# A change to a kernel

A Trainium2 kernel in Tile. Each change is traced through the code before it is run; then its result is given, and at the end why.

## The inputs

From the reference program:

~~~python
kernel_name = 'mk_adaln_ffn_d2_seqx_r4_bd91c2'
~~~

The reference program's inputs, by name, type and shape:

~~~text
x: float32 [128, 64, 1024]
cond_128: float32 [128, 128]
fside_S_0: float32 [64]
L0_cond_W0: float32 [128, 128]
L0_cond_b0: float32 [128]
L0_cond_W1: float32 [128, 128]
L0_cond_b1: float32 [128]
L0_cond_W2: float32 [128, 8]
L0_cond_b2: float32 [8]
L0_cond_weight: float32 [8, 64, 64, 1]
L0_cond_bias_k: float32 [8, 64]
L0_ffn_W_base: float32 [1024, 1024]
L0_ffn_b_base: float32 [1024]
L0_ffn_W_gate: float32 [8, 1024]
L0_ffn_W_thr: float32 [1, 1024]
L0_ffn_b_thr: float32 [1]
L0_ffn_A: float32 [8, 16, 1024]
L0_ffn_B: float32 [8, 1024, 16]
L1_cond_weight: float32 [64, 16, 9]
L1_cond_c_weight: float32 [64, 128]
L1_ffn_gate_w: float32 [8, 1024]
L1_ffn_base_w: float32 [1024, 1024]
L1_ffn_base_b: float32 [1024]
L1_ffn_lora_A: float32 [8, 16, 1024]
L1_ffn_lora_B: float32 [8, 1024, 16]
~~~

## The kernel

This version passes the check below. Parts that the changes do not touch are left out, as marked.

~~~python
# ... lines 1 to 3 stand in the diff
from concourse import mybir
from concourse.masks import make_identity
# ... lines 6 to 11 stand in the diff
AX = mybir.AxisListType
PSUM = bass.MemoryType.PSUM
DRAM = bass.MemoryType.DRAM
P = 128
H = 1024
KC = H // P
KH = KC // 2
NBLK = 64
NSUP = NBLK // 2
E = 8
ER = 128
NG = ER + 10
CUT = {
# ... lines 25 to 27 left out
NR = 292
NCOL = 2 * 290 + 2 * 292
PIECE = 73
@with_exitstack
def two_layers(
    ctx: ExitStack,
    tc: tile.TileContext,
# ... lines 35 to 41 stand in the diff
    lb0: bass.AP,
    toep: bass.AP,
    w1a: bass.AP,
    w1b: bass.AP,
    bias1: bass.AP,
    lb1: bass.AP,
    out: bass.AP,
):
    nc = tc.nc
# ... lines 51 to 56 stand in the diff
    res = ctx.enter_context(tc.tile_pool(name="res", bufs=2))
    ps_m = ctx.enter_context(tc.tile_pool(name="ps_m", bufs=2, space=PSUM))
    ps_c = ctx.enter_context(tc.tile_pool(name="ps_c", bufs=6, space=PSUM))
    def psm(name):
# ... lines 61 to 85 stand in the diff
            (0, P), (P, 2 * P), (2 * P, 3 * P), (3 * P, 3 * P + E), (3 * P + E, 3 * P + E + 64),
            (3 * P + E + 64, 3 * P + E + 65), (3 * P + E + 65, 3 * P + E + 66),
# ... lines 88 to 94 stand in the diff
    nc.gpsimd.iota(iota, pattern=[[1, E]], base=0, channel_multiplier=0, allow_small_or_imprecise_dtypes=True)
    diag = const.tile([P, 8, P], F32, name="diag", tag="toep")
    nc.gpsimd.memset(diag[:, 0:4], 0.0)
    nbthr = const.tile([P, 1], F32, name="nbthr")
    nc.vector.tensor_scalar_mul(nbthr, bthr_sb, -1.0)
    def xtile(name, slot):
        return xin.tile([P, 8 * (P + 1)], F32, name=name, tag=f"x{slot}")
    def load_x(i):
        t = xtile(f"x_{i}", i // 2 % 2)
        nc.sync.dma_start(out=t[:, 0:H], in_=x[i])
        return t[:, 0:H]
    def split(t, raw, c):
        nc.scalar.copy(t[:, 0, c], raw)
        nc.vector.tensor_sub(t[:, 1, c], raw, t[:, 0, c].bitcast(F32))
    class Weights:
        SUMS = {5: (0, 1), 6: (3, 5), 7: (3, 0), 4: (2, 6)}
# ... lines 111 to 160 stand in the diff
            self.w = {
                (g, p): dram.tile([P, 2, KH * CUT[g][0]], F32, name=f"wd{g}{p}") for g in "ab" for p in (4, 5, 6, 7)
            }
            self.queue = []
            self.pair = 3
            self.steps = self.all()
        def slot(self, i, k=1):
            v = self.room[:, i * PIECE : (i + k) * PIECE]
            return v if k == 1 else v.rearrange("p (k c) -> p k c", k=k)
        def later(self, out, in_):
            self.queue.append((out, in_))
        def split(self, s, dst, c0, m):
            i = self.pair
            self.pair = 8 - i
            hi, lo = self.slot(i)[:, 0:m], self.slot(i + 1)[:, 0:m]
            nc.vector.tensor_copy(hi.bitcast(FR), s)
            nc.vector.tensor_sub(lo.bitcast(FR), s, hi)
            self.later(dst[:, :, c0 : c0 + m], self.slot(i, 2)[:, :, 0:m])
        def all(self):
            units = [(W, c) for W in (W1a, W1b) for c in range(0, KH * W.n, PIECE)]
            def load(i, u, q):
                if u < len(units):
                    W, c = units[u]
                    m = min(PIECE, KH * W.n - c)
                    self.later(self.slot(i)[:, 0:m], W.src[:, q, c : c + m])
            for i in range(3):
                load(i, 0, i)
            yield
            yield
            for u, (W, c) in enumerate(units):
                m = min(PIECE, KH * W.n - c)
                s0, s1, s2 = (self.slot(i)[:, 0:m] for i in range(3))
                nc.gpsimd.tensor_sub(s0, s1, s0)
                yield
                self.split(s0, self.w[W.g, 5], c, m)
                nc.gpsimd.tensor_sub(s1, s2, s1)
                nc.gpsimd.tensor_sub(s0, s2, s0)
                load(2, u, 3)
                yield
                self.split(s1, self.w[W.g, 7], c, m)
                load(1, u + 1, 1)
                yield
                self.split(s0, self.w[W.g, 6], c, m)
                nc.gpsimd.tensor_sub(s2, s2, s0)
                load(0, u + 1, 0)
                yield
                self.split(s2, self.w[W.g, 4], c, m)
                load(2, u + 1, 2)
                yield
        def step(self):
            for out_, in_ in self.queue:
# ... lines 212 to 219 stand in the diff
        nc.scalar.dma_start(out=t, in_=src.partition_broadcast(P))
        return t
    order = tc.manual_schedule()
    order.__enter__()
    def spin(name, n):
        t = psc(name)
        for _ in range(n):
            nc.tensor.matmul(t, lhsT=warm[:, 0:P], rhs=warm, start=True, stop=True)
    W0a = Weights(w0a, 0, "a")
# ... lines 229 to 312 stand in the diff
        def __init__(self, name):
            self.name = name
            self.op = {}
# ... lines 316 to 324 stand in the diff
            nc.scalar.copy(h, self.t[p])
            l = half.tile([P, KH, P], FR, name=f"l{p}_{self.name}", tag="l" + p)
            nc.vector.tensor_sub(l, self.t[p], h.bitcast(F32))
            self.op[p] = (h, l)
        def s1(self, eng=nc.gpsimd):
            self.new("S1")
            eng.tensor_add(self.t["S1"], self.t["A21"], self.t["A22"])
        def s2(self):
            self.t["S2"] = t = self.t["A11"]
            nc.vector.tensor_sub(t, self.t["S1"], t)
        def s3(self):
            self.t["S3"] = t = self.t["A21"]
            nc.vector.tensor_sub(t, self.t["A11"], t)
# ... lines 338 to 366 stand in the diff
        wt = w[p]
        for k in range(KH):
            for m, (lhs, rhs) in enumerate(((h, 0), (h, 1), (l, 0))):
                nc.tensor.matmul(
                    ps[:, 0:n], lhsT=lhs[:, k], rhs=wt[:, rhs, k],
                    start=first and k == 0 and m == 0, stop=k == KH - 1 and m == 2,
                    skip_group_check=not first,
                )
    class Nothing:
        def __getattr__(self, name):
            return lambda *_: None
    class Pair:
        def __init__(self, src, layer, Wa, Wb, B, gating):
            self.name = src.name
            self.src = src
            self.W, self.B = {"a": Wa, "b": Wb}, B
            self.gating = gating
            self.bank = {}
            self.r = {}
            self.hw = {}
# ... lines 387 to 392 left out
        def rtile(self, g, what, bufs=1):
# ... lines 394 to 398 left out
        def part(self, g, what):
            n = CUT[g][0]
            nc.vector.tensor_add(self.rtile(g, what), self.bank[g + "Y"][:, 0:n], self.r[g + "p1"][:, 0:n])
# ... lines 402 to 433 left out
        def moe(self, g, b):
            t, d = {"X": (0, 0), "Z": (0, 1), "V": (1, 0), "Y": (1, 1)}[b]
            n, _, off = CUT[g]
# ... lines 437 to 444 left out
        def add_resid(self, eng, dst, g, t, d, other=None):
# ... lines 446 to 453 left out
        def done(self, g, b):
# ... lines 455 to 457 left out
            if b == "X":
                self.rtile(g, "c11", 2)
                dst = self.r[g + "c11"]
                self.add_resid(nc.vector, dst, g, 0, 0, self.bank[g + "X"])
            else:
                dst = src = self.r[g + {"Z": "r1", "V": "r2", "Y": "p1"}[b]]
                if g + b == "bZ":
                    self.rtile(g, "c11", 2)
                    dst = self.r[g + "c11"]
                nc.vector.tensor_add(dst[:, o:m], self.bank[g + b][:, o:m], src[:, o:m])
            self.src.store(t, c0, c1, dst[:, o:m])
    def pieces(v, row, c0, c1):
        _, nrow, width = v.shape
# ... lines 471 to 485 left out
    def gate0(nm, g):
# ... lines 487 to 497 left out
        ad = small.tile([P, E], F32, name=f"ad_{nm}", tag="ad")
        nc.vector.tensor_scalar(ad, ex, er, th, ALU.mult, ALU.subtract)
        nc.vector.tensor_scalar_max(ad, ad, 0.0)
        ws = small.tile([P, 1], F32, name=f"ws_{nm}", tag="ws")
        nc.vector.tensor_reduce(ws, ad, AX.X, ALU.add)
        wz = small.tile([P, 1], F32, name=f"wz_{nm}", tag="wz")
        nc.vector.scalar_tensor_tensor(wz, ws, 0.0, ws, ALU.is_equal, ALU.add)
        nc.vector.reciprocal(wz, wz)
        w = small.tile([P, E], F32, name=f"w_{nm}", tag="wt")
        nc.vector.tensor_scalar(w, ad, wz, 2.0, ALU.mult, ALU.mult)
        return w
    class Source0(Tokens):
        def __init__(self, j):
            super().__init__(f"a{j}")
            self.rows = aggb
            self.j = j
            self.x = {}
            self.ab = {}
        def loads(self, after=None):
            for t in (1, 0):
                i = 2 * self.j + t
                self.x[t] = load_x(i)
            self.mixing()
# ... lines 521 to 529 stand in the diff
        def block(self, t, n):
            p = (("A11", "A12"), ("A21", "A22"))[t][n]
            self.new(p)
            m = psm(f"mx_{self.name}_{t}_{n}")
            xt = self.x[t]
            dg = diag[:, 2 * (self.j % 2) + t, :]
            for q in range(KH):
                k = KH * n + q
                nc.tensor.matmul(
                    m[:, q * P : (q + 1) * P], lhsT=xt[:, k * P : (k + 1) * P], rhs=dg, start=True, stop=True
                )
            nc.vector.tensor_add(
                self.t[p],
                m.rearrange("p (k c) -> p k c", k=KH),
                self.ab[t].unsqueeze(1).to_broadcast([P, KH, P]),
            )
        def plus(self, t):
            nc.gpsimd.tensor_add(self.x[t], self.x[t], bias0_sb)
# ... lines 548 to 556 left out
    def gate1(nm, g):
# ... lines 558 to 574 left out
        nc.vector.scalar_tensor_tensor(
            o2, iota, ix[:, 1:2], w2.to_broadcast([P, E]), ALU.is_equal, ALU.mult
        )
        w = small.tile([P, E], F32, name=f"w_{nm}", tag="wt")
        nc.vector.tensor_add(w, o1, o2)
        return w
    class Source1(Tokens):
        def __init__(self, j):
            super().__init__(f"b{j}")
            self.rows = ctxb
            self.j = j
            self.x = {}
            self.ab = {}
            self.r = {}
        def loads(self):
            for t in (1, 0):
                i = 2 * self.j + t
                xf = xtile(f"xc_{i}", 0)
                xc = xf.rearrange("p (s t) -> p s t", s=8)
                nc.gpsimd.memset(xc[0:64, :, 0:1], 0.0)
                nc.gpsimd.memset(xc[64:128, :, P : P + 1], 0.0)
                v = x1[i].rearrange("(g c) s t -> s c g t", c=16)
                for s in range(8):
# ... lines 598 to 603 stand in the diff
            for t in (0, 1):
                i = 2 * self.j + t
                r = xtile(f"xr_{i}", 1)
                rv = r[:, 0:H].rearrange("p (s t) -> p s t", s=8)
                nc.sync.dma_start(out=rv[:, 4:8], in_=x1[i][:, 0:4])
                nc.sync.dma_start(out=rv[:, 0:4], in_=x1[i][:, 4:8])
                self.r[t] = r[:, 0:H]
        def residual_plus(self):
            for t in (0, 1):
                nc.gpsimd.tensor_add(self.r[t], self.r[t], bias1_sb)
        def block(self, t, n):
            lo_, hi_ = (("A11", "A12"), ("A21", "A22"))[t]
            if n == 0:
                self.new(lo_)
                self.new(hi_)
            m = psm(f"cv_{self.name}_{t}_{n}")
            xc = self.x[t]
            for g in range(4):
                for j in range(2):
                    nc.tensor.matmul(
                        m[:, g * P : (g + 1) * P],
                        lhsT=xc[:, 4 * n + g, j : j + P],
                        rhs=toep_sb[:, g, j, :],
                        start=j == 0,
                        stop=j == 1,
                    )
            mv = m.rearrange("p (g q o) -> p g q o", g=4, q=8)
            bv = self.ab[t][:, 64 * n : 64 * n + 64].rearrange("p (g o) -> p g o", g=4).unsqueeze(2)
            for q0, p in ((0, lo_), (KH, hi_)):
                nc.vector.tensor_add(
                    self.t[p][:, :, 64 * n : 64 * n + 64].rearrange("p q (g o) -> p g q o", g=4),
                    mv[:, :, q0 : q0 + KH],
                    bv.to_broadcast([P, 4, KH, 16]),
                )
        def resid(self, t, c0, c1):
# ... lines 639 to 656 stand in the diff
        pr.prod("a", 6)
        pr.part("a", "r1")
        at("a6")
        pr.prod("a", 2)
        pr.gate(0)
        pr.src.residual_plus()
        at("a2")
        pr.prod("a", 7)
        pr.part("a", "r2")
        pr.rest("a")
        at("a7")
        pr.prod("a", 5)
        pr.both("a")
        at("a5")
        pr.prod("a", 4)
        pr.turn(0)
        pr.gate(1)
# ... lines 674 to 681 stand in the diff
        pr.prod("b", 4)
        nxt.block(1, 0)
        nxt.block(1, 1)
        nxt.load_ab(0)
        pr.turn(1)
        at("b4")
        pr.prod("b", 1)
        pr.keep("b")
        nxt.s1()
        nxt.parts("A22")
        for b in "VY":
            pr.moe("a", b)
            pr.done("a", b)
        at("b1")
        pr.prod("b", 6)
        pr.part("b", "r1")
        pr.rest("b")
        nxt.block(0, 0)
        nxt.block(0, 1)
        nxt.plus(1)
        at("b6")
        pr.prod("b", 2)
        nxt.parts("A11")
        nxt.s3()
        nxt.s2()
        at("b2")
        pr.prod("b", 7)
        pr.part("b", "r2")
        nxt.parts("S2")
        at("b7")
        pr.prod("b", 5)
        pr.both("b")
        nxt.plus(0)
        nxt.parts("A12")
        for b in "XV":
            pr.moe("b", b)
            pr.done("b", b)
        nxt.s4()
        at("b5")
        pr.prod("b", 3)
        nxt.parts("S3")
        for b in "YZ":
            pr.moe("b", b)
            pr.done("b", b)
        nxt.parts("S1")
        nxt.parts("S4")
# ... lines 728 to 872 stand in the diff
        src = nxt
    order.__exit__(None, None, None)
def _layout(a):
    import numpy as np
    f = {k: np.asarray(v) for k, v in a.items()}
    perm = np.arange(H).reshape(P, 8)[:, [4, 5, 6, 7, 0, 1, 2, 3]].T.reshape(-1)
    major = np.arange(H).reshape(P, 8).T.reshape(-1)
    def weights(base, low, gates, order, rows):
        bt = base.T[:, order]
        head = np.zeros((H, NG), np.float32)
        head[:, 0:ER] = low.reshape(ER, H).T
        n = ER
        for g in gates:
            head[:, n : n + g.shape[0]] = g.T
            n += g.shape[0]
        res = []
        for g in "ab":
            n, halves, _ = CUT[g]
            q = np.zeros((2, 2, P, KH, n), np.float32)
            for d, (o, c0, c1) in enumerate(halves):
                w = np.zeros((H, n), np.float32)
                if o:
# ... lines 895 to 904 stand in the diff
        for n, halves, off in CUT.values():
            for d, (o, c0, c1) in enumerate(halves):
                res[:, off + d * n + o : off + d * n + o + c1 - c0] = bt[:, c0:c1]
        return res
    w0 = weights(
        f["L0_ffn_W_base"], f["L0_ffn_A"], [f["L0_ffn_W_gate"], f["L0_ffn_W_thr"]], perm,
        lambda w: w.reshape(2, KH, P, -1).transpose(0, 2, 1, 3),
    )
    ident = np.arange(H)
    w1 = weights(
        f["L1_ffn_base_w"], f["L1_ffn_lora_A"], [f["L1_ffn_gate_w"]], ident,
        lambda w: w.reshape(P, 2, KH, -1).transpose(1, 0, 2, 3),
    )
    mw = f["L0_cond_weight"][..., 0]
    cw = f["L1_cond_weight"].reshape(4, 16, 16, 9)
    toep = np.zeros((8, 16, 4, 2, 8, 16), np.float32)
    for s in range(8):
        for j in range(2):
            for p in range(8):
                k = 8 * j + s - p
                if 0 <= k <= 8:
                    toep[s, :, :, j, p, :] = cw[:, :, :, k].transpose(2, 0, 1)
    d = {
        "x": f["x"].reshape(NBLK, P, H),
        "chain": np.concatenate(
            [
                f["cond_128"].T, f["L0_cond_W0"], f["L0_cond_W1"], f["L0_cond_W2"], f["L1_cond_c_weight"].T,
                f["L0_cond_b0"].reshape(P, 1), f["L0_cond_b1"].reshape(P, 1),
            ],
# ... lines 934 to 947 stand in the diff
    return {k: np.ascontiguousarray(v) for k, v in d.items()}
def kernel(**inputs):
    import concourse.bacc as bacc
    from concourse.bass_utils import run_bass_kernel_spmd as run
    nc = bacc.Bacc("TRN2", target_bir_lowering=False, num_devices=1)
    arrays, args = {}, []
    for name, a in _layout(inputs).items():
        arrays[f"in_{name}"] = a
        args.append(nc.dram_tensor(f"in_{name}", a.shape, mybir.dt.from_np(a.dtype), kind="ExternalInput").ap())
    args.append(nc.dram_tensor("out_0", (NBLK, P, H), F32, kind="ExternalOutput").ap())
    with tile.TileContext(nc) as tc:
        two_layers(tc, *args)
    r = run(nc, [arrays], core_ids=[0])
    return r.results[0]["out_0"].reshape(P, 64, H)
~~~

## The check

Each version is built for the chip and then run in the instruction-level simulator with its race detector on. The run must end, and the outputs must be finite and agree with the reference within bounds. A version can fail by a data race, a semaphore race, a deadlock, NaN or inf, wrong values, a read of memory that it has not written, or a refusal by the build. The simulator fills memory that was never written with NaN and refuses most reads of bytes that still belong to an earlier tile. Tile gives a tile its slot at its first write; tiles of one tag take their slots in the order in which the code first writes them, while other ready work may be reordered; a deadlock over slots is found when the kernel is built.

## Change 1, to the kernel above

~~~diff
--- before.py
+++ after.py
@@ -1,3 +1,4 @@
+import itertools
 from contextlib import ExitStack
 import concourse.bass as bass
 import concourse.tile as tile
@@ -6,6 +7,7 @@
 from concourse._compat import with_exitstack
 F32 = mybir.dt.float32
 FR = mybir.dt.float32r
+BF = mybir.dt.bfloat16
 U32 = mybir.dt.uint32
 AF = mybir.ActivationFunctionType
 ALU = mybir.AluOpType
@@ -35,7 +37,9 @@
     x: bass.AP,
     chain: bass.AP,
     rows: bass.AP,
-    mixwb: bass.AP,
+    mixi: bass.AP,
+    mixw: bass.AP,
+    mixb: bass.AP,
     w0a: bass.AP,
     w0b: bass.AP,
     bias0: bass.AP,
@@ -51,6 +55,7 @@
     const = ctx.enter_context(tc.tile_pool(name="const", bufs=1))
     dram = ctx.enter_context(tc.tile_pool(name="dram", bufs=1, space=DRAM))
     wa_pool = ctx.enter_context(tc.tile_pool(name="wa", bufs=1))
+    wb_pool = ctx.enter_context(tc.tile_pool(name="wb", bufs=1))
     xin = ctx.enter_context(tc.tile_pool(name="xin", bufs=2))
     half = ctx.enter_context(tc.tile_pool(name="half", bufs=1))
     small = ctx.enter_context(tc.tile_pool(name="small", bufs=2))
@@ -61,25 +66,35 @@
         return ps_m.tile([P, 512], F32, name=name, tag="m")
     def psc(name):
         return ps_c.tile([P, 512], F32, name=name, tag="c")
-    start = tc.tile_pool(name="start", bufs=1)
-    startup = start.__enter__()
-    warm = startup.tile([P, 512], mybir.dt.bfloat16, name="warm")
+    def room(pool, tag):
+        return pool.tile([P, 2, KH * CUT[tag[1]][0]], F32, name=f"room_{tag}_{next(serial)}", tag=tag)
+    serial = itertools.count()
+    warm = res.tile([P, 512], BF, name="warm", tag="c11", bufs=2)
     nc.vector.memset(warm, 0.0)
-    hot = startup.tile([P, 1], F32, name="hot")
+    scratch = const.tile([P, 2 * NCOL], F32, name="scratch", tag="lora")
+    taken = 0
+    def take(n):
+        nonlocal taken
+        taken += n
+        return scratch[:, taken - n : taken]
+    hot = take(1)
     nc.scalar.activation(hot, warm[:, 0:1], AF.Gelu)
-    chain_sb = startup.tile([P, 3 * P + E + 64 + 2], F32, name="chain_sb")
+    chain_sb = take(3 * P + E + 64 + 2)
     nc.sync.dma_start(out=chain_sb, in_=chain)
-    mixwb_sb = startup.tile([P, 64 * 65], F32, name="mixwb_sb")
-    nc.gpsimd.memset(mixwb_sb[:, 0 : 32 * 65], 0.0)
-    nc.vector.memset(mixwb_sb[:, 32 * 65 :], 0.0)
-    for q in range(4):
-        nc.sync.dma_start(out=mixwb_sb[0:E, q * 1040 : (q + 1) * 1040], in_=mixwb[:, q * 1040 : (q + 1) * 1040])
-    attT = startup.tile([P, P], F32, name="attT")
-    nc.vector.memset(attT, 0.0)
-    rows_sb = startup.tile([P, E + 64], F32, name="rows_sb")
+    rows_sb = take(E + 64)
     nc.scalar.dma_start(out=rows_sb, in_=rows[0 : E + 64].partition_broadcast(P))
     bthr_sb = const.tile([P, 1], F32, name="bthr_sb")
     nc.scalar.dma_start(out=bthr_sb, in_=rows[E + 64 :].partition_broadcast(P))
+    mixi_sb = take(E * 64)
+    nc.sync.dma_start(out=mixi_sb, in_=mixi)
+    mix_room = room(wb_pool, "wb2").rearrange("p a c -> p (a c)")[:, 0:2048].rearrange("p (a c) -> p a c", a=4)
+    mixw_sb, agg = mix_room[:, 0:2], mix_room[:, 2:4]
+    nc.gpsimd.memset(mixw_sb, 0.0)
+    mixb_sb = take(64)
+    nc.vector.memset(mixb_sb, 0.0)
+    nc.sync.dma_start(out=mixb_sb[0:E], in_=mixb)
+    attT = take(P)
+    nc.vector.memset(attT, 0.0)
     cond_sb, cW0_sb, cW1_sb, cW2_sb, cwT_sb, cb0_sb, cb1_sb = (
         chain_sb[:, c0:c1]
         for c0, c1 in (
@@ -88,7 +103,6 @@
         )
     )
     cb2_sb, fs_sb = rows_sb[:, 0:E], rows_sb[:, E : E + 64]
-    mixw_sb, mixb_sb = mixwb_sb[:, 0 : 64 * 64], mixwb_sb[:, 64 * 64 :]
     ident = const.tile([P, P], F32, name="ident")
     make_identity(nc, ident)
     iota = const.tile([P, E], F32, name="iota")
@@ -111,50 +125,45 @@
         def __init__(self, src, layer, g):
             self.src, self.layer, self.g = src, layer, g
             self.n = CUT[g][0]
+            self.pool = wa_pool if g == "a" else wb_pool
             self.w = {}
             self.raw = {}
         def __getitem__(self, p):
             return self.w[p]
-        def alloc(self, pool, ps=range(1, 8)):
-            for p in ps:
-                self.w[p] = pool.tile(
-                    [P, 2, KH, self.n], FR, name=f"w{self.layer}{self.g}{p}", tag=f"w{self.g}{p}"
-                )
-        def load(self, ks, room, q0=0):
-            nq = room.shape[2]
-            for i, k in enumerate(ks):
-                nc.sync.dma_start(out=room[:, i], in_=self.src[k][:, q0 : q0 + nq])
-            for q in range(nq):
-                self.raw[(1, 0, 3, 2)[q0 + q], ks] = room[:, :, q]
-        def sum(self, p, ks, room=None, eng=nc.gpsimd):
+        def alloc(self, p):
+            self.w[p] = self.pool.tile(
+                [P, 2, KH, self.n], FR, name=f"w{self.layer}{self.g}{p}", tag=f"w{self.g}{p}"
+            )
+        def view(self, r):
+            return r[:, 0 : KH * self.n].rearrange("p (k c) -> p k c", k=KH)
+        def load(self, p, r, eng=nc.sync):
+            eng.dma_start(out=r[:, 0 : KH * self.n], in_=self.src[:, (1, 0, 3, 2).index(p)])
+            self.raw[p] = self.view(r)
+        def sum(self, p, r=None):
             a, b = self.SUMS[p]
-            if room is None:
-                room = self.raw[a if p == 4 else b, ks]
-            eng.tensor_sub(room, self.raw[a, ks], self.raw[b, ks])
-            self.raw[p, ks] = room
-        def move(self, p, ks, room):
-            nc.scalar.copy(room, self.raw[p, ks])
-            self.raw[p, ks] = room
-        def split(self, p, ks):
-            split(self.w[p], self.raw[p, ks], slice(ks[0], ks[-1] + 1))
+            r = self.raw[a if p in (4, 6) else b] if r is None else self.view(r)
+            nc.gpsimd.tensor_sub(r, self.raw[a], self.raw[b])
+            self.raw[p] = r
+        def split(self, p):
+            self.alloc(p)
+            for k in range(0, KH, 2):
+                split(self.w[p], self.raw[p][:, k : k + 2], slice(k, k + 2))
     class Lora:
         def __init__(self, src, name):
             self.src, self.name = src, name
-        def load(self):
+        def load(self, r, eng=nc.sync):
+            self.raw = r[:, 0:NCOL]
+            eng.dma_start(out=self.raw, in_=self.src)
+        def split(self):
+            self.alloc()
+            split(self.t, self.raw, slice(0, NCOL))
+        def alloc(self):
             self.t = const.tile([P, 2, NCOL], FR, name=self.name, tag="lora")
-            for g in "ab":
-                n, _, off = CUT[g]
-                for d in range(2):
-                    c = slice(off + d * n, off + d * n + n)
-                    r = res.tile([P, NR], F32, name=f"{self.name}{off}_{d}", tag="c11", bufs=2)
-                    nc.sync.dma_start(out=r[:, 0:n], in_=self.src[:, c])
-                    split(self.t, r[:, 0:n], c)
-        def load_at(self, room):
-            self.raw = room
-            nc.sync.dma_start(out=room, in_=self.src)
-        def split(self):
-            self.t = const.tile([P, 2, NCOL], FR, name=self.name, tag="lora")
-            split(self.t, self.raw, slice(0, NCOL))
+        def part(self, i):
+            c = slice(i * NCOL // 4, (i + 1) * NCOL // 4)
+            r = res.tile([P, NR], F32, name=f"{self.name}{i}", tag="c11", bufs=2)[:, 0 : NCOL // 4]
+            nc.sync.dma_start(out=r, in_=self.src[:, c])
+            split(self.t, r, c)
     class Ahead:
         def __init__(self):
             self.room = diag[:, 4:8].rearrange("p k c -> p (k c)")
@@ -212,8 +221,8 @@
                 nc.scalar.dma_start(out=out_, in_=in_)
             self.queue = []
             next(self.steps, None)
-        def fetch(self, W, pool, p):
-            W.alloc(pool, (p,))
+        def fetch(self, W, p):
+            W.alloc(p)
             nc.gpsimd.dma_start(out=W[p], in_=self.w[W.g, p].rearrange("p h (k c) -> p h k c", k=KH))
     def bias_row(src, name):
         t = const.tile([P, H], F32, name=name, tag="bias")
@@ -229,84 +238,110 @@
     W0b = Weights(w0b, 0, "b")
     W1a = Weights(w1a, 1, "a")
     W1b = Weights(w1b, 1, "b")
-    W0a.alloc(wa_pool)
-    K01, K23 = (0, 1), (2, 3)
-    for ks in (K01, K23):
-        W0a.load(ks, startup.tile([P, 2, 4, W0a.n], F32, name=f"st0a{ks[0]}"))
-    xs = {t: load_x(t) for t in (1, 0)}
-    queue = [(p, ks) for p in (1, 2, 3, 6, 7, 5, 4) for ks in (K01, K23)]
-    def fill(n):
-        for _ in range(min(n, len(queue))):
-            W0a.split(*queue.pop(0))
+    B0 = Lora(lb0, "lora0")
+    B1 = Lora(lb1, "lora1")
+    r4, r6, r1, r5, r7 = (room(wb_pool, f"wb{p}") for p in (4, 6, 1, 5, 7))
+    xs = {}
+    W0a.load(1, r4[:, 0])
+    xs[1] = load_x(1)
+    W0a.load(0, r4[:, 1])
+    W0a.load(3, r6[:, 0])
+    xs[0] = load_x(0)
+    W0a.load(2, r6[:, 1])
+    for q in range(2):
+        nc.sync.dma_start(out=mixw_sb[0:E, q], in_=mixw[:, q * 512 : (q + 1) * 512])
+    W0b.load(1, r5[:, 0])
+    W0b.load(0, r5[:, 1])
+    W0b.load(3, r7[:, 0])
+    W0b.load(2, r7[:, 1])
+    bias0_sb = bias_row(bias0, "bias0_sb")
     spin("spin0", 8)
     hid = psm("hid0")
     nc.tensor.matmul(hid[:, 0:P], lhsT=cW0_sb, rhs=cond_sb, start=True, stop=True)
-    h1 = startup.tile([P, P], F32, name="h1")
+    h1 = take(P)
     nc.scalar.activation(h1, hid[:, 0:P], AF.Gelu, bias=cb0_sb)
     spin("spin1", 1)
     hid = psm("hid1")
     nc.tensor.matmul(hid[:, 0:P], lhsT=cW1_sb, rhs=h1, start=True, stop=True)
-    h2 = startup.tile([P, P], F32, name="h2")
+    h2 = take(P)
     nc.scalar.activation(h2, hid[:, 0:P], AF.Gelu, bias=cb1_sb)
     nc.scalar.activation(hot, h2[:, 0:1], AF.Exp)
     spin("spin2", 1)
     lg_ps = psm("lg_ps")
     nc.tensor.matmul(lg_ps[:, 0:E], lhsT=h2, rhs=cW2_sb, start=True, stop=True)
     spin("spin3", 6)
-    lg = startup.tile([P, E], F32, name="lg")
+    sel = take(2 * P).rearrange("p (t b c) -> p t b c", t=2, b=2)
+    nc.vector.tensor_copy(
+        sel, ident[:, 0:4].rearrange("p (t b) -> p t b", t=2).unsqueeze(3).to_broadcast([P, 2, 2, 64])
+    )
+    lg = take(E)
     nc.vector.tensor_add(lg, lg_ps[:, 0:E], cb2_sb)
-    nmx = startup.tile([P, 1], F32, name="nmx0")
+    nmx = take(1)
     nc.vector.tensor_reduce(nmx, lg, AX.X, ALU.max, negate=True)
-    fill(1)
-    att = startup.tile([P, E], F32, name="att")
-    asum = startup.tile([P, 1], F32, name="asum")
+    att, asum = take(E), take(1)
     nc.scalar.activation(att, lg, AF.Exp, bias=nmx, accum_out=asum)
-    arec = startup.tile([P, 1], F32, name="arec")
+    arec = take(1)
     nc.vector.reciprocal(arec, asum)
     nc.vector.tensor_scalar_mul(att, att, arec)
-    fill(1)
+    bc_ps = psm("bc_ps")
+    for t in range(2):
+        nc.tensor.matmul(
+            bc_ps[:, t * E : (t + 1) * E], lhsT=sel[:, t].rearrange("p b c -> p (b c)"), rhs=att,
+            start=True, stop=True,
+        )
     at_ps = psm("at_ps")
     nc.tensor.transpose(at_ps[0:E, 0:P], att, ident)
+    bc = take(2 * E)
+    nc.vector.tensor_copy(bc, bc_ps[:, 0 : 2 * E])
     nc.vector.tensor_copy(attT[0:E], at_ps[0:E, 0:P])
-    spin("spin4", 2)
+    W0a.split(1)
+    def first_mix(t):
+        acc = take(64)
+        m = mixi_sb.rearrange("p (e o) -> p e o", e=E)
+        for e in range(E):
+            s = bc[:, t * E + e : t * E + e + 1]
+            if e == 0:
+                nc.vector.tensor_scalar_mul(acc, m[:, e], s)
+                continue
+            for r0, r1_, dst in (
+                ((0, P, acc),)
+                if e < E - 1
+                else ((0, 64, diag[0:64, t, 0:64]), (64, P, diag[64:P, t, 64:P]))
+            ):
+                nc.vector.scalar_tensor_tensor(
+                    dst, m[r0:r1_, e], s[r0:r1_], acc[r0:r1_], ALU.mult, ALU.add
+                )
+    ab0 = take(2 * P)
     ab_ps = psm("ab_ps")
-    nc.tensor.matmul(ab_ps[:, 0:64], lhsT=attT, rhs=mixb_sb, start=True, stop=True)
-    ab = startup.tile([P, 64], F32, name="ab")
-    nc.vector.tensor_copy(ab, ab_ps[:, 0:64])
+    for b in range(4):
+        nc.tensor.matmul(
+            ab_ps[:, b * 64 : b * 64 + 64], lhsT=attT[:, b : b + 1].to_broadcast([P, P]), rhs=mixb_sb,
+            start=True, stop=True,
+        )
+    nc.tensor.matmul(ab_ps[:, 256:320], lhsT=attT, rhs=mixb_sb, start=True, stop=True)
+    nc.tensor.matmul(ab_ps[:, 320:384], lhsT=cond_sb, rhs=cwT_sb, start=True, stop=True)
+    first_mix(1)
+    nc.vector.tensor_copy(ab0, ab_ps[:, 0:256])
+    first_mix(0)
+    ab, cx = take(64), take(64)
+    nc.vector.tensor_copy(ab, ab_ps[:, 256:320])
+    nc.vector.tensor_add(cx, ab_ps[:, 320:384], fs_sb)
     aggb = dram.tile([NBLK, P], F32, name="aggb")
     nc.scalar.dma_start(out=aggb.rearrange("n (b o) -> (n b) o", b=2), in_=ab)
-    for ks in (K01, K23):
-        W0a.sum(5, ks)
-        W0a.sum(6, ks, startup.tile([P, 2, W0a.n], F32, name=f"ts0a{ks[0]}"))
-    agg = startup.tile([P, 64, 64], F32, name="agg")
-    av = agg.rearrange("b i o -> b (i o)")
-    for q in range(8):
-        mp = psc(f"mp_{q}")
-        nc.tensor.matmul(mp, lhsT=attT, rhs=mixw_sb[:, q * 512 : (q + 1) * 512], start=True, stop=True)
-        if q % 2:
-            nc.vector.tensor_copy(av[:, q * 512 : (q + 1) * 512], mp)
-        else:
-            nc.scalar.copy(av[:, q * 512 : (q + 1) * 512], mp)
-        if q % 2:
-            fill(1)
-    cx_ps = psm("cx_ps")
-    nc.tensor.matmul(cx_ps[:, 0:64], lhsT=cond_sb, rhs=cwT_sb, start=True, stop=True)
-    spin("spin5", 8)
-    cx = startup.tile([P, 64], F32, name="cx")
-    nc.vector.tensor_add(cx, cx_ps[:, 0:64], fs_sb)
     ctxb = dram.tile([NBLK, P], F32, name="ctxb")
-    for t in (1, 0):
-        for b in range(2):
-            nc.sync.dma_start(
-                out=diag[64 * b : 64 * b + 64, t, 64 * b : 64 * b + 64], in_=agg[2 * t + b : 2 * t + b + 1]
-            )
+    nc.scalar.dma_start(out=ctxb.rearrange("n (b o) -> (n b) o", b=2), in_=cx)
+    for p in (5, 6, 7):
+        W0a.sum(p, r1[:, 0] if p == 6 else None)
     aggd = dram.tile([P, 64, 64], F32, name="aggd")
-    nc.sync.dma_start(out=aggd, in_=agg)
-    nc.scalar.dma_start(out=ctxb.rearrange("n (b o) -> (n b) o", b=2), in_=cx)
-    for p in (7, 4):
-        for ks in (K01, K23):
-            W0a.sum(p, ks)
-    fill(4)
+    def mixing(q):
+        mp = psm(f"mp_{q}")
+        nc.tensor.matmul(mp, lhsT=attT, rhs=mixw_sb[:, q % 2], start=True, stop=True)
+        nc.scalar.copy(agg[:, q % 2], mp)
+        nc.sync.dma_start(
+            out=aggd.rearrange("b i o -> b (i o)")[:, q * 512 : (q + 1) * 512], in_=agg[:, q % 2]
+        )
+        if q < 6:
+            nc.sync.dma_start(out=mixw_sb[0:E, q % 2], in_=mixw[:, (q + 2) * 512 : (q + 3) * 512])
     x1 = [dram.tile([P, KC, P], F32, name=f"x1_{i}", tag=f"x1_{i}") for i in range(NBLK)]
     SLOT = {"A21": "ta", "A22": "tb", "A12": "tb", "S1": "tc", "A11": "td"}
     class Tokens:
@@ -316,9 +351,9 @@
             self.t = {}
         def new(self, p):
             self.t[p] = half.tile([P, KH, P], F32, name=f"{p}_{self.name}", tag=SLOT[p])
-        def load_ab(self, t, pool=None):
+        def load_ab(self, t):
             i = 2 * self.j + t
-            self.ab[t] = (pool or res).tile([P, P], F32, name=f"ab{t}_{self.name}", tag=f"ab{t if pool else 0}", bufs=1)
+            self.ab[t] = res.tile([P, P], F32, name=f"ab{t}_{self.name}", tag="ab", bufs=1)
             nc.sync.dma_start(out=self.ab[t], in_=self.rows[i].partition_broadcast(P))
         def parts(self, p):
             h = half.tile([P, KH, P], FR, name=f"h{p}_{self.name}", tag="h" + p)
@@ -338,29 +373,6 @@
         def s4(self):
             self.t["S4"] = t = self.t["A12"]
             nc.vector.tensor_sub(t, t, self.t["S2"])
-        def all(self, fill):
-            self.block(0, 0)
-            self.parts("A11")
-            self.block(1, 0)
-            self.block(1, 1)
-            self.s1(nc.vector)
-            self.parts("A22")
-            self.s3()
-            self.s2()
-            self.parts("S2")
-            self.block(0, 1)
-            fill(1)
-            self.parts("A12")
-            fill(1)
-            self.s4()
-            self.parts("S3")
-            fill(1)
-            self.parts("S1")
-            fill(1)
-            self.parts("S4")
-            fill(10)
-            self.plus(1)
-            self.plus(0)
     LEFT = {1: "A11", 2: "A12", 3: "S4", 4: "A22", 5: "S1", 6: "S2", 7: "S3"}
     def prod(p, ps, tok, w, n, first):
         h, l = tok.op[LEFT[p]]
@@ -521,9 +533,6 @@
         def mixing(self):
             for t in (1, 0):
                 i = 2 * self.j + t
-                if self.j == 0:
-                    self.load_ab(t, startup)
-                    continue
                 dg = diag[:, 2 * (self.j % 2) + t, :]
                 for b in range(2):
                     nc.sync.dma_start(out=dg[64 * b : 64 * b + 64, 64 * b : 64 * b + 64], in_=aggd[2 * i + b])
@@ -598,6 +607,8 @@
                     o = 1 if s < 4 else 0
                     nc.sync.dma_start(out=xc[16 * s : 16 * s + 16, :, o : o + P], in_=v[s])
                 self.x[t] = xc
+                if t and not self.j:
+                    nc.sync.dma_start(out=toep_sb, in_=toep)
         def plus(self, t):
             pass
         def residual(self):
@@ -639,18 +650,17 @@
             return pieces(self.r[t].rearrange("p (s t) -> p t s", s=8), lambda u: u, c0, c1)
         def store(self, t, c0, c1, src):
             nc.sync.dma_start(out=out[2 * self.j + t][:, c0:c1], in_=src)
-    def run_pair(pr, nxt, steps=None, late=False):
+    def run_pair(pr, nxt, steps=None):
         steps = steps or {}
         def at(place):
             for f in steps.get(place, ()):
                 f()
         def loads():
+            nxt.load_ab(1)
             nxt.loads()
-            nxt.load_ab(1)
         pr.src.residual()
         at("a0")
-        if not late:
-            loads()
+        loads()
         pr.prod("a", 1)
         pr.keep("a")
         at("a1")
@@ -674,8 +684,6 @@
         at("a4")
         pr.prod("a", 3)
         at("a3")
-        if late:
-            loads()
         for b in "XZ":
             pr.moe("a", b)
             pr.done("a", b)
@@ -728,145 +736,99 @@
         at("b3")
     src = Source0(0)
     src.x = xs
-    src.mixing()
-    bias0_sb = bias_row(bias0, "bias0_sb")
-    src.all(fill)
-    B0 = Lora(lb0, "lora0")
-    B0.load()
-    start.__exit__(None, None, None)
-    wb_pool = ctx.enter_context(tc.tile_pool(name="wb", bufs=1))
-    K0, K1, K2, K3 = ((k,) for k in range(KH))
-    class Second:
-        def __init__(self, W, slot):
-            self.W, self.slot = W, slot
-        def spare(self, t):
-            r = half.tile([P, KH * P], F32, name=f"st{self.W.layer}{t}{len(self.W.raw)}", tag=t)
-            return r[:, 0 : self.W.n].unsqueeze(1)
-        def load0(self):
-            W = self.W
-            for ks in (K0, K1):
-                t = xtile(f"st{W.layer}{ks[0]}", self.slot)
-                W.load(ks, t[:, 0 : 3 * W.n].rearrange("p (k q c) -> p k q c", k=1, q=3))
-        def load1(self):
-            W = self.W
-            self.own = wb_pool.tile([P, 2, 4, W.n], F32, name=f"st{W.layer}w", tag="wb5")
-            W.load(K23, self.own[:, :, 0:2])
-            W.load(K23, self.own[:, :, 2:3], 3)
-            for ks, t, q in ((K0, "tc", 3), (K1, "td", 3), (K2, "ta", 2), (K3, "tb", 2)):
-                W.load(ks, self.spare(t).unsqueeze(1), q)
-        def sums0(self):
-            W = self.W
-            for i, ks in enumerate((K0, K1)):
-                W.sum(5, ks, self.own[:, i, 3:4])
-                t = res.tile([P, NR], F32, name=f"ws{W.layer}{i}", tag="c11", bufs=2)
-                W.sum(6, ks, t[:, 0 : W.n].unsqueeze(1))
-                W.sum(7, ks)
-        def raws0(self):
-            W = self.W
-            for p in (2, 1, 3):
-                for ks in (K0, K1):
-                    W.split(p, ks)
-            for ks in (K0, K1):
-                W.sum(4, ks, eng=nc.vector)
-        def rest0(self):
-            W = self.W
-            for p in (6, 7, 4):
-                for ks in (K0, K1):
-                    W.split(p, ks)
-            for ks, t in ((K0, "tc"), (K1, "td")):
-                W.move(5, ks, self.spare(t))
-        def raws1(self):
-            W = self.W
-            W.split(1, K23)
-            W.sum(5, K23)
-            W.split(2, K23)
-            for i, ks in enumerate((K2, K3)):
-                W.split(3, ks)
-                for p in (0, 1, 2, 5):
-                    W.raw[p, ks] = W.raw[p, K23][:, i : i + 1]
-                t = res.tile([P, NR], F32, name=f"ws{W.layer}{i + 2}", tag="c11", bufs=2)
-                W.sum(6, ks, t[:, 0 : W.n].unsqueeze(1))
-                W.sum(4, ks)
-                W.sum(7, ks)
-        def rest1(self):
-            W = self.W
-            for ks, t in ((K2, "ta"), (K3, "tb")):
-                W.move(5, ks, self.spare(t))
-            for p in (6, 4, 7):
-                for ks in (K2, K3):
-                    W.split(p, ks)
-            W.alloc(wb_pool, (5,))
-            for ks in (K0, K1, K2, K3):
-                W.split(5, ks)
-    two0 = Second(W0b, 1)
-    two0.load0()
+    src.ab = {t: ab0[:, t * P : (t + 1) * P] for t in range(2)}
+    src.block(1, 0)
+    src.block(1, 1)
+    src.s1(nc.vector)
+    src.block(0, 0)
+    src.parts("A11")
+    mixing(0)
+    mixing(1)
+    src.s3()
+    src.s2()
+    src.parts("S2")
+    W0a.split(6)
+    src.parts("A22")
+    src.block(0, 1)
+    src.parts("A12")
+    W0a.split(2)
+    W0a.sum(4)
+    def step(*fs):
+        return [lambda: [f() for f in fs]]
+    def spare():
+        W = W0b
+        rooms = [half.tile([P, KH * P], F32, name=f"room_{t}", tag=t) for t in ("ta", "tb", "tc", "td")]
+        for k, r in enumerate(rooms):
+            nc.scalar.copy(r[:, 0 : W.n], W.raw[5][:, k])
+        W.raw[5] = rooms
+    def split5():
+        W = W0b
+        W.alloc(5)
+        for k in range(KH):
+            split(W[5], W.raw[5][k][:, 0 : W.n], k)
+    def part(W, p):
+        return lambda: W.split(p)
+    def total(W, p):
+        return lambda: W.sum(p)
+    def left(p):
+        return lambda: src0.parts(p)
+    src0 = src
     steps0 = {
-        "a0": [lambda: W0b.alloc(wb_pool, (1, 2, 3, 4, 6, 7)), two0.load1, two0.sums0],
-        "a1": [two0.raws0],
-        "a6": [two0.rest0],
-        "a2": [two0.raws1],
-        "a7": [two0.rest1],
+        "a1": step(lambda: mixing(2), lambda: mixing(3), left("S3"), part(W0a, 7), part(W0b, 1), total(W0b, 5)),
+        "a6": step(lambda: mixing(4), lambda: mixing(5), left("S1"), part(W0a, 5), part(W0b, 3), total(W0b, 7), total(W0b, 6)),
+        "a2": step(
+            lambda: mixing(6), lambda: mixing(7), part(W0a, 4), part(W0b, 2), total(W0b, 4),
+            lambda: src0.plus(1), lambda: src0.plus(0),
+        ),
+        "a7": step(src0.s4, left("S4"), part(W0a, 3), B0.alloc, lambda: B0.part(0), lambda: B0.part(1)),
+        "a4": step(part(W0b, 4), lambda: B0.part(2), lambda: B0.part(3)),
+        "a3": step(spare, part(W0b, 6), part(W0b, 7), split5),
     }
-    B1 = Lora(lb1, "lora1")
     ahead = Ahead()
-    class Change:
-        def __init__(self):
-            self.raw = {}
-        def load(self, pool, tag, *ws):
-            room = pool.tile([P, 2, KH * CUT[tag[1]][0]], F32, name=f"st_{tag}", tag=tag)
-            for i, (W, p) in enumerate(ws):
-                r = room[:, i, 0 : KH * W.n].rearrange("p (k c) -> p k c", k=KH)
-                nc.sync.dma_start(
-                    out=r, in_=W.src[:, {1: 0, 3: 2, 2: 3}[p]].rearrange("p (k c) -> p k c", k=KH)
-                )
-                self.raw[W.g, p] = r
-        def split(self, W, p):
-            W.alloc(wa_pool if W is W1a else wb_pool, (p,))
-            for k in (0, 2):
-                nc.scalar.copy(W[p][:, 0, k : k + 2], self.raw[W.g, p][:, k : k + 2])
-                nc.vector.tensor_sub(
-                    W[p][:, 1, k : k + 2], self.raw[W.g, p][:, k : k + 2], W[p][:, 0, k : k + 2].bitcast(F32)
-                )
-        def fetch(self, W, p):
-            ahead.fetch(W, wa_pool if W is W1a else wb_pool, p)
-    change = Change()
-    def do(name, *args):
-        return lambda: getattr(change, name)(*args)
-    def load_lora():
-        room = wb_pool.tile([P, 2, KH * NR], F32, name="st_lora1", tag="wb7")
-        B1.load_at(room[:, 0, 0:NCOL])
-    steps_mid = {k: [ahead.step] for k in ("a6", "a2", "a5", "b1", "b6", "b7")}
+    rooms = {}
+    def load(W, p, tag, i=0):
+        def go():
+            if i == 0:
+                rooms[tag] = room(W0a.pool if tag[1] == "a" else W0b.pool, tag)
+            r = rooms[tag][:, i]
+            (B1.load(r, nc.scalar) if W is B1 else W.load(p, r, nc.scalar))
+        return go
+    def fetch(W, p):
+        return lambda: ahead.fetch(W, p)
+    def load_bias():
+        nonlocal bias1_sb
+        bias1_sb = bias_row(bias1, "bias1_sb")
+    bias1_sb = None
+    steps_mid = {k: [ahead.step] for k in ('a6', 'a2', 'a5', 'b4', 'b1', 'b6')}
     steps_last = {
-        "a1": [do("load", wa_pool, "wa1", (W1a, 2), (W1a, 3))],
-        "a2": [do("fetch", W1a, 6)],
-        "a7": [do("split", W1a, 2)],
-        "a5": [do("fetch", W1a, 7)],
-        "a3": [do("fetch", W1a, 5), do("split", W1a, 3)],
-        "b4": [do("load", wb_pool, "wb4", (W1a, 1), (W1b, 1)), do("fetch", W1a, 4)],
-        "b1": [do("split", W1a, 1)],
-        "b6": [do("load", wb_pool, "wb6", (W1b, 2), (W1b, 3))],
-        "b2": [do("split", W1b, 1)],
-        "b7": [do("fetch", W1b, 4)],
-        "b5": [load_lora],
-        "b3": [do("split", W1b, 2)],
+        "a1": step(load(W1a, 2, "wa1")),
+        "a6": step(load(W1a, 3, "wa1", 1)),
+        "a5": step(part(W1a, 2)),
+        "a4": step(fetch(W1a, 6)),
+        "a3": step(fetch(W1a, 7), part(W1a, 3), load_bias),
+        "b4": step(load(W1a, 1, "wb4")),
+        "b6": step(load(W1b, 1, "wb4", 1), part(W1a, 1), fetch(W1a, 5)),
+        "b2": step(fetch(W1a, 4), load(W1b, 2, "wb6")),
+        "b7": step(part(W1b, 1), load(W1b, 3, "wb6", 1)),
+        "b5": step(load(B1, 0, "wb7")),
+        "b3": step(part(W1b, 2)),
     }
     steps1 = {
-        "a1": [do("split", W1b, 3)],
-        "a6": [B1.split, do("fetch", W1b, 6)],
-        "a2": [do("fetch", W1b, 5)],
-        "a5": [do("fetch", W1b, 7)],
+        "a1": step(fetch(W1b, 4), part(W1b, 3)),
+        "a6": step(B1.split),
+        "a7": step(fetch(W1b, 6)),
+        "a4": step(fetch(W1b, 5)),
+        "a3": step(fetch(W1b, 7)),
     }
     for j in range(NSUP):
         last_ = j == NSUP - 1
         if last_:
             toep_sb = const.tile([P, 4, 2, P], F32, name="toep_sb", tag="toep")
-            nc.sync.dma_start(out=toep_sb, in_=toep)
         nxt = Source1(0) if last_ else Source0(j + 1)
         run_pair(
-            Pair(src, 0, W0a, W0b, B0, gate0), nxt, steps_last if last_ else steps_mid if j else steps0, j == 0
+            Pair(src, 0, W0a, W0b, B0, gate0), nxt, steps_last if last_ else steps_mid if j else steps0
         )
         src = nxt
-    bias1_sb = bias_row(bias1, "bias1_sb")
     for j in range(NSUP):
         nxt = Source1(j + 1) if j + 1 < NSUP else Nothing()
         run_pair(Pair(src, 1, W1a, W1b, B1, gate1), nxt, None if j else steps1)
@@ -895,10 +857,8 @@
                     w[:, 0:o] = head
                 w[:, o : o + c1 - c0] = bt[:, c0:c1]
                 q[:, d] = rows(w)
-            res.append(q.reshape(4, P, KH, n)[[0, 1, 3, 2]].transpose(2, 1, 0, 3))
+            res.append(q.reshape(4, P, KH * n)[[0, 1, 3, 2]].transpose(1, 0, 2))
         return res
-    def wide(q):
-        return q.transpose(1, 2, 0, 3).reshape(P, 4, -1)
     def lora(b, order):
         bt = b.transpose(0, 2, 1).reshape(ER, H)[:, order]
         res = np.zeros((ER, NCOL), np.float32)
@@ -934,14 +894,16 @@
             axis=1,
         ),
         "rows": np.concatenate([f["L0_cond_b2"], f["fside_S_0"], f["L0_ffn_b_thr"]]),
-        "mixwb": np.concatenate([mw.transpose(0, 2, 1).reshape(E, 64 * 64), f["L0_cond_bias_k"]], axis=1),
+        "mixi": np.concatenate([mw.transpose(2, 0, 1).reshape(64, E * 64)] * 2),
+        "mixw": mw.transpose(0, 2, 1).reshape(E, 64 * 64),
+        "mixb": f["L0_cond_bias_k"],
         "w0a": w0[0],
         "w0b": w0[1],
         "bias0": f["L0_ffn_b_base"],
         "lb0": lora(f["L0_ffn_B"], perm),
         "toep": toep.reshape(P, 4, 2, P),
-        "w1a": wide(w1[0]),
-        "w1b": wide(w1[1]),
+        "w1a": w1[0],
+        "w1b": w1[1],
         "bias1": f["L1_ffn_base_b"][major],
         "lb1": lora(f["L1_ffn_lora_B"], ident),
     }
~~~

### Trace

1. The diff, in order.
   - Header: imports `itertools`, adds `BF`; arguments `mixi`, `mixw` and `mixb` replace `mixwb`.
   - Pools: `wb_pool` opens early and `start` goes. `warm` moves to tag `c11`; `scratch` (tag `lora`) is carved by `take`; `mix_room` uses tag `wb2`.
   - `Weights`/`Lora`: raw weights sit in `room` tiles, and `split` allocates.
   - Startup: `first_mix` builds `diag` slots 0 and 1 on chip; `ab0` comes from broadcast matmuls; `mixing(q)` writes `aggd` in eight column pieces.
   - `Tokens`/`Source0`: `all` goes; `load_ab` has one tag `ab`; the `j == 0` branch of `mixing` goes.
   - `run_pair`: `late` goes, so `loads()` always runs after `at("a0")`.
   - Steps: `steps0`, `steps_mid`, `steps_last` and `steps1` are rewritten; `bias1_sb` moves to `load_bias`.
   - `_layout`: new weight and mix layouts.

2. Does `take` overrun `scratch`? NCOL = 580 + 584 = 1164, so 2328 columns. The takes are hot 1, chain 458, rows 72, mixi 512, mixb 64, attT 128, h1 128, h2 128, sel 256, lg 8, nmx 1, att 8, asum and arec 2, bc 16, two acc 128, ab0 256, ab and cx 128. The total is 2294, which fits.

3. When is `scratch` displaced? `B0.alloc` (tag `lora`, one slot) stands at `a7`. The last use of `scratch` is `attT` in `mixing(7)`, at `a2`, which is earlier. Each `B0.part` moves 291 columns through a 292-column `c11` tile, and all four are done by `a4`, before the first `pr.moe("a", b)`. `warm` takes 1024 bytes of a `c11` slot, against 1168 for `NR` floats. No cycle appears here.

4. Is `first_mix` right? `mixi` is `mw.transpose(2, 0, 1)`, that is (i, e, o), stacked twice, so partition 64b+i carries row i. `sel[:, t]` puts `ident[k, 2t+b]` in column (b, c), so the product with `att` places `att[2t+b]` on partition 64b+c. The last trip, e = 7, writes `diag[0:64, t, 0:64]` and `diag[64:P, t, 64:P]` with inputs from the same partitions. The off-diagonal blocks were zeroed by `nc.gpsimd.memset(diag[:, 0:4], 0.0)`. Values match the old DMA from `agg`.

5. `ab_ps` receives four 64-column matmuls plus two more, 384 columns in one bank, each `start=True`. The Trainium skill's PSUM page says that `first_mm` clears the written bits and leaves data; each is a single, non-accumulating matmul on its own columns, so nothing is lost. `ab0[:, t*P:(t+1)*P]` holds batches 2t and 2t+1, the row that `load_ab` used to broadcast.

6. Do the in-place weight sums destroy a raw too early? For W0a: `split(1)` precedes `sum(5)`, which overwrites raw 1; `sum(7)` overwrites raw 0 after `sum(5)` read it; `sum(6)` goes to `r1[:, 0]`; `sum(4)` overwrites raw 2 after `W0a.split(2)`. For W0b: `part(W0b, 1)` precedes `total(W0b, 5)`; `part(W0b, 3)`, then `total(W0b, 7)`, then `total(W0b, 6)` into raw 3; `part(W0b, 2)` precedes `total(W0b, 4)`. All are in the needed order.

7. Are rooms freed before their tags are rewritten? `wb1` is written at `a1`, after `W0a.split(6)` and `W0a.sum(4)`. `wb2` is written at `a2`, after `mixing(7)` in the same list. `wb4` is written at `a4`, after W0a 7 (`a1`) and 5 (`a6`). `wb6` is written at `a3`, after W0a 4 (`a2`) and 3 (`a7`). `wb7` follows the splits of W0b 4 and 6. `wb5` comes last, after `spare` copied raw 5 and after the split of 7. The tags are drained in order.

8. Who writes `aggd` before its first read? The only writer is `mixing(q)`, with `out=aggd.rearrange("b i o -> b (i o)")[:, q * 512 : (q + 1) * 512]`. One call covers all 128 batches but only eight of the 64 values of i. Before the loop the code calls `mixing(0)` and `mixing(1)`: columns 0 to 1023 of 4096.
   The rest come from `steps0`: q = 2 and 3 at `a1`, 4 and 5 at `a6`, 6 and 7 at `a2`.

9. The reader is `Source0.loads`, which ends in `self.mixing()`. With the `j == 0` branch gone that method still issues `nc.sync.dma_start(out=dg[64 * b : 64 * b + 64, 64 * b : 64 * b + 64], in_=aggd[2 * i + b])`, a whole 64 by 64 row. In pair 0 `nxt` is `Source0(1)`, so i = 3 and then 2, rows 4 to 7.
   `run_pair` traces `at("a0")`, then `loads()`, then `pr.prod("a", 1)`, and only then `at("a1")`. `steps0` has no `a0` entry. The removed `if late: loads()` stood after `at("a3")`, behind every one of these places.

10. Could dependency tracking repair the order? Tracking follows the traced order. A read traced before `mixing(2)` makes the later writes wait for the read, as a write-after-read; it cannot make the read wait for them. The DMA for batch 7 therefore takes 1024 written and 3072 unwritten values on every schedule. `aggd` is one buffer, with no earlier writer of columns 1024 to 4095. Partitions 16 to 63 of each 64-row block of `diag[:, 2:4]` get NaN fill, and nothing rewrites them before `nxt.block(1, 0)`, traced after `pr.prod("b", 4)` in pair 0.

11. Remaining places. `load_bias` at `a3` of the last pair follows the last `bias0_sb` read, since `Source0(31).plus` ran in pair 30 and `Source1.plus` is `pass`. `x_2` and `x_3` go to tag `x1`, now unused by staging. `toep` is loaded inside `Source1(0).loads`, before its first block. The SBUF total cannot be formed from the printed lines.

12. Weighing: slot order, in-place sums and startup arithmetic hold. The early read of `aggd` is certain on every schedule and comes at the start of pair 0. The forecast is a read of DRAM never written, with NaN in tokens 1 as its consequence if the read itself were let through.

Verdict before the run: it reads memory that it has not written, or goes out of bounds (chance of passing: 4 in 100).

### Result

The version produced NaN or inf.

~~~text
NonfiniteError: aggd_214 has 3072 nan elements, 75%
~~~

## Trying a fix

Steps 8 to 10 found this fault. The 3072 NaN elements of `aggd_214` are columns 1024 to 4095 of one batch row, 75% of its 4096. Pair 0 must trace `loads()` after `mixing(7)`; restoring the removed `late` branch for that pair alone supplies this.

~~~diff
--- before.py
+++ after.py
@@ -651,5 +651,5 @@
         def store(self, t, c0, c1, src):
             nc.sync.dma_start(out=out[2 * self.j + t][:, c0:c1], in_=src)
-    def run_pair(pr, nxt, steps=None):
+    def run_pair(pr, nxt, steps=None, late=False):
         steps = steps or {}
         def at(place):
@@ -661,5 +661,6 @@
         pr.src.residual()
         at("a0")
-        loads()
+        if not late:
+            loads()
         pr.prod("a", 1)
         pr.keep("a")
@@ -685,4 +686,6 @@
         pr.prod("a", 3)
         at("a3")
+        if late:
+            loads()
         for b in "XZ":
             pr.moe("a", b)
@@ -827,5 +830,5 @@
         nxt = Source1(0) if last_ else Source0(j + 1)
         run_pair(
-            Pair(src, 0, W0a, W0b, B0, gate0), nxt, steps_last if last_ else steps_mid if j else steps0
+            Pair(src, 0, W0a, W0b, B0, gate0), nxt, steps_last if last_ else steps_mid if j else steps0, j == 0
         )
         src = nxt
~~~

All eight `mixing` calls are traced by `a2`, so the reads of rows 4 to 7 after `a3` depend on every column write. The loads still precede `nxt.block(1, 0)` at `b4`, and no new tile or byte of space is added. Pairs after the first keep their place. The remaining risk is a later fault that the NaN stop hid, in the rewritten weight steps or in lines left out; the slot order recounted in the trace speaks against one. Chance of passing: 88 in 100.

The patched version passed the check.

The run confirms that the patch cures the fault in the check; the patched version was not run on a chip. It takes back one part of the change, the early `loads()` in pair 0. "Pair 0 must trace `loads()` after `mixing(7)`" is too strong: only the reads in `self.mixing()` must. `load_x` and `load_ab` read nothing from `aggd`, so the patch holds them back further than the fault asks. Leaving them early and tracing only `self.mixing()` late, or tracing the six later `mixing` calls before `loads()`, would also put every write of `aggd` before the read.

## Why change 1 failed

Tile tracks dependencies in the order of the trace, so every piece of a row has to be traced before the first read of the whole row. Before the change, one full store before the loop, `nc.sync.dma_start(out=aggd, in_=agg)`, protected that read, and in pair 0 `late` also kept it back.

A chip would be harmed too (not run): `diag[:, 2:4]` would take whatever DRAM held there, so tokens 1 would be mixed with it.

The trace in hindsight. The forecast named the right fault; the run reported it as NaN in `aggd`, where the verdict's class was a read of unwritten memory. Steps 8 to 10 decided it, and they hold. The 2294 of 2328 scratch columns in step 2 also recount.

Steps 2 to 7 closed doubts over scratch, slot order and in-place sums. The patched version passed with those lines unchanged, which settles these doubts for the check. Step 11 left the SBUF total open; the build went through. The trace named no second fault, and the run showed none.

To carry over. When a single full store to a buffer is split into pieces spread over later steps, find the first traced read and check that every piece it covers is traced before it; also check that a removed delay flag was not what kept that read late.
